# A change to a kernel

A Trainium2 kernel in raw Bass. Each change is traced through the code before it is run; then its result is given, and at the end why.

## The inputs

From the reference program:

~~~python
kernel_name = 'mk_flamingo_gated_d2_seqx_r8_fbb3c4'
~~~

The reference program's inputs, by name, type and shape:

~~~text
x: float32 [16, 128, 256]
ctx_2048: float32 [16, 128, 256]
g_xattn: float32 [2]
g_ffn: float32 [2]
L0_ffn_W_syn: float32 [1024, 256]
L0_ffn_b_syn: float32 [1024]
L0_ffn_W_out: float32 [256, 1024]
L0_ffn_b_out: float32 [256]
L0_ffn_gamma: float32 [256]
L0_ffn_beta: float32 [256]
L1_xattn_ssm_kernel: float32 [16, 256]
L1_xattn_D: float32 [16]
L1_ffn_gate_w: float32 [64, 256]
L1_ffn_w_gate_up: float32 [64, 352, 256]
L1_ffn_w_down: float32 [64, 256, 176]
L1_ffn_ws_gate_up: float32 [704, 256]
L1_ffn_ws_down: float32 [256, 352]
~~~

## The kernel

This version passes the check below. Parts that the changes do not touch are left out, as marked.

~~~python
import concourse.bass as bass
from concourse import mybir
from contextlib import ExitStack
def build(nc, x, ctxn, ctxT, ctxH, toep, gates_in, wsynT, woutT, bsyn, bout, gamma, beta, ssm_D,
          gateT, wexp, wd1, wsgu, wsd, out):
    f32, bf16, i32, u32 = mybir.dt.float32, mybir.dt.bfloat16, mybir.dt.int32, mybir.dt.uint32
    ALU = mybir.AluOpType
    ACT = mybir.ActivationFunctionType
    AX = mybir.AxisListType
    P = 128
    NT = 16
    D = 256
# ... lines 13 to 18 left out
    TOPK = 102
# ... lines 20 to 26 left out
    T = NT * P
    E = 64
    K = 6
    F = 176
    F1 = F - P
    GU = 368
    CAP = 256
    ROW = 272
    CT, CE, CW = D, D + 1, D + 1 + K
    FS = [(0, P), (P, P), (2 * P, 96)]
# ... lines 37 to 42 stand in the diff
    kv_rows = nc.dram_tensor("kv_rows", (EARLY_HEADS, P, 2 * NT * NCOL), f32, kind="Internal").ap()
    with ExitStack() as ctx:
        def sb(name, shape, dt=f32):
            return ctx.enter_context(nc.sbuf_tensor(name, shape, dt))
        def sem(name):
            return ctx.enter_context(nc.semaphore(name))
        X = sb("X", [P, NT, D])
        Z = sb("Z", [P, NT * N])
# ... lines 51 to 57 left out
        OT = H2[:, :, :].rearrange("p b (c d) -> p (b c) d", c=2).rearrange("p (l b) d -> p l b d", l=2)
# ... lines 59 to 79 left out
        ident = sb("ident", [P, P])
# ... lines 81 to 84 left out
        tg = sb("tg", [P, 4])
        stats = sb("stats", [P, NT, 6])
        eps2 = sb("eps2", [P, 2])
        mv = sb("mv", [P, NT, 2])
        mvt = sb("mvt", [P, NT, 2])
        rstd = sb("rstd", [P, NT])
# ... lines 91 to 112 left out
        H = Z[:, 0:NT * ROW].rearrange("p (t d) -> p t d", t=NT)
        back = [b.rearrange("p (t d) -> p t d", t=NT) for b in (qT[:, :, :, :].rearrange("p l b i -> p (l b i)"), Z[:, 0:NT * D])]
        H2f = H2[:, :, :].rearrange("p t d -> p (t d)")
        shid = H2f[:, 0:1536].rearrange("p (a c t) -> p a c t", a=2, c=3)
        ssil = H2f[:, 1536:3072].rearrange("p (a c t) -> p a c t", a=2, c=3)
# ... lines 118 to 139 stand in the diff
        tri = sb("tri", [P, P], bf16)
        trii = sb("trii", [E, E], bf16)
        ones = sb("ones", [P, P], bf16)
        iota_e = sb("iota_e", [P, E])
        iota_row = sb("iota_row", [P, E])
        pid = sb("pid", [P, 1])
        dump = sb("dump", [P, 1])
# ... lines 147 to 153 stand in the diff
        e6 = sb("e6", [P, 2, 2, K])
        den = sb("den", [P, 2, 2])
        mask = sb("mask", [P, 2, 2, E], bf16)
# ... lines 157 to 163 stand in the diff
        toki = sb("toki", [P, 8, 2], i32)
        cnt_f = sb("cnt_f", [E, P])
        nb_i = sb("nb_i", [E, P], i32)
        nb_j = sb("nb_j", [E, P], i32)
# ... lines 168 to 171 left out
        bvals = sb("bvals", [P, 3, P])
        rows_f = sb("rows_f", [P, 3, P])
        gidx = sb("gidx", [P, P], i32)
        gvalid = sb("gvalid", [P, P])
# ... lines 176 to 188 stand in the diff
        small_in = sem("small_in")
# ... lines 190 to 200 left out
        stats_done, var5_ready, rstd5_ready = sem("stats_done"), sem("var5_ready"), sem("rstd5_ready")
# ... lines 202 to 238 left out
        o3T_done = sem("o3T_done")
        x3_done = sem("x3_done")
        out_done = sem("out_done")
        v_step = sem("v_step")
        p_step = sem("p_step")
        l_step = sem("l_step")
        gate_in = sem("gate_in")
# ... lines 246 to 248 left out
        c_done = sem("c_done")
        wd1_zero = sem("wd1_zero")
        hid1_zero = sem("hid1_zero")
# ... lines 252 to 254 left out
        rT_ready = sem("rT_ready")
# ... lines 256 to 258 left out
        mask_ready = sem("mask_ready")
# ... lines 260 to 266 left out
        base_ready = sem("base_ready")
# ... lines 268 to 273 left out
        y_done = sem("y_done")
        y_ready = sem("y_ready")
        tok_ready = sem("tok_ready")
# ... lines 277 to 279 left out
        brow_done = sem("brow_done")
# ... lines 281 to 290 stand in the diff
        o_silu = sem("o_silu")
        o_hid = sem("o_hid")
        o_y = sem("o_y")
        o_yr = sem("o_yr")
# ... lines 295 to 301 stand in the diff
        xs_in = [sem(f"xs_in{s}") for s in range(4)]
# ... lines 303 to 305 left out
        def alone(eng, name):
            eng.sem_inc(tick[name], 1)
# ... lines 308 to 324 left out
        def _(sp):
# ... lines 326 to 380 left out
            def load_weights(e, s, done):
                sp.dma_start(w_sb[:, s, :], wexp[e]).then_inc(done, 16)
                sp.dma_start(wd1_sb[0:F1, s, :], wd1[e]).then_inc(done, 16)
            def load_rows(e, s):
                sp.dma_start(xs_sb[:, s].rearrange("p b d -> p (b d)"),
                             rows_v[e, 0:CAP, :].rearrange("(p b) d -> p (b d)", b=2)).then_inc(xs_in[s], 16)
# ... lines 387 to 390 left out
            sp.wait_ge(scattered, 16 * NT * K)
            for s in range(4):
                load_rows(s, s)
            with sp.Fori(1, E // 4) as i:
                for s in range(4):
                    e = 4 * i + s
                    sp.wait_ge(tok_ready, e - 3)
                    sp.wait_ge(y_done, e - 3)
# ... lines 399 to 417 stand in the diff
                             acc[0][c * 4 * P:(c + 1) * 4 * P, :].rearrange("(t p) d -> p t d", p=P)).then_inc(back_in[c], 16)
            for c in range(4):
                if c < 3:
                    sp.wait_ge(sum_done, c + 1)
                else:
                    sp.wait_ge(sum3_step, 2)
                sp.dma_start(out[4 * c:4 * c + 4].rearrange("t p d -> p t d"), X[:, 4 * c:4 * c + 4, :]).then_inc(out_done, 16)
            sp.wait_ge(out_done, 64)
        @block.gpsimd
        def _(pool):
# ... lines 428 to 433 left out
            pool.affine_select(out=ident[:, :], in_=ident[:, :], compare_op=ALU.not_equal, fill=1.0,
                               base=0, pattern=[[-1, P]], channel_multiplier=1)
            pool.iota(iota9[:, :], pattern=[[1, 9]], base=0, channel_multiplier=0,
                      allow_small_or_imprecise_dtypes=True).then_inc(consts, 1)
            def pow_input(c):
                pool.wait_ge(var_ready, c + 1)
                pool.tensor_tensor(rstd[:, 4 * c:4 * c + 4], mv[:, 4 * c:4 * c + 4, 1], neghalf[:, 0:4], ALU.pow).then_inc(rstd_ready, 1)
            pool.memset(tri[:, :], 1.0)
# ... lines 442 to 454 stand in the diff
            def pow_tile(t, ready, done):
                pool.wait_ge(ready, t + 1)
                alone(pool, "pool")
                pool.tensor_tensor(rstd[:, bass.ds(t, 1)], mv[:, t, 1:2], neghalf[:, 0:1], ALU.pow).then_inc(done, 1)
# ... lines 459 to 493 left out
            pool.iota(fill[:, :, CT:CT + 1], pattern=[[P, 2], [0, 1]], base=T, channel_multiplier=1,
                      allow_small_or_imprecise_dtypes=True).then_inc(c_done, 1)
            pool.wait_ge(c_done, 1)
            with pool.Fori(0, E) as i:
                pool.dma_start(rows_v[i, 0:CAP, :].rearrange("(p b) d -> p (b d)", b=2),
                               fill[:, :, :].rearrange("p b d -> p (b d)")).then_inc(filled, 16)
# ... lines 500 to 505 left out
            for h in range(EARLY_HEADS, NH):
                pool.wait_ge(conv_done, h - 1)
# ... lines 508 to 517 stand in the diff
            pool.wait_ge(filled, 16 * E)
            for i in range(NPAIR // 2):
                for par in range(2):
                    u = 2 * i + par
                    pool.wait_ge(slots_ready, u + 1)
                    for q in range(2):
                        for k in range(K):
                            pool.indirect_dma_start(
                                out=xs_rows[:, :],
                                out_offset=bass.IndirectOffsetOnAxis(ap=slot[:, 2 * u + q, k:k + 1], axis=0),
# ... lines 528 to 539 stand in the diff
                alone(pool, "pool")
                if not (first and g < 2):
                    pool.wait_ge(added[s % 2], 32 * turn)
                    alone(pool, "pool")
                for j in range(2):
                    pool.indirect_dma_start(
                        out=acc[s % 2][:, :], out_offset=bass.IndirectOffsetOnAxis(ap=toki[:, g, j:j + 1], axis=0),
                        in_=y_sb[:, s, j, :], in_offset=None, compute_op=ALU.add).then_inc(added[s % 2], 16)
            for g in range(8):
                add_rows(0, g, True)
# ... lines 550 to 570 stand in the diff
            pool.tensor_tensor(X[:, 12:16, :], X[:, 12:16, :], back[0][:, 12:16, :], ALU.add).then_inc(sum3_step, 1)
        @block.tensor
        def _(pe):
# ... lines 574 to 672 left out
            with pe.Fori(1, EARLY_HEADS // 2) as i:
                conv(2 * i, 0, i, False)
                conv(2 * i + 1, 1, i, False)
# ... lines 676 to 691 stand in the diff
                return pe.matmul(o, ones[:, :], macc[:, par, :], start=False, stop=True)
            def logits(u, par):
                pe.wait_ge(h_ready, u + 1)
# ... lines 695 to 734 stand in the diff
            pe.wait_ge(nb_ready, 1)
            pe.matmul(pT[1][:, 0:E], nb_b[:, :], trii[:, :], start=True, stop=True)
# ... lines 737 to 744 stand in the diff
# ... lines 745 to 792 left out
# ... lines 793 to 817 stand in the diff
                                (bet_b, beta, D), (D_b, ssm_D, NH)):
                act.dma_start(dst[:, :], bc(src, n)).then_inc(small_in, 16)
            act.wait_ge(small_in, 96)
            act.activation(tg[:, :], gates[:, :], ACT.Tanh).then_inc(tg_ready, 1)
# ... lines 822 to 841 left out
            for r in range(ROUNDS):
                act.wait_ge(thr_ready, r + 1)
                with act.Fori(NTD, NT) as t:
                    m = act.activation(ajunk[:, t - NTD, :], z[:, t, :], ACT.Sign, bias=nthr[:, bass.ds(t, 1)],
                                       accum_out=cnt[:, bass.ds(t, 1)])
# ... lines 847 to 858 left out
            def evac_hidden(b, par):
# ... lines 860 to 862 left out
                act.activation(hidT[:, par, :].rearrange("p (a n) -> p a n", a=2), psum[:, 2 + 2 * par:4 + 2 * par, :],
                               ACT.Copy).then_inc(hidT_ready, 1)
            def evac_q(b, par):
# ... lines 866 to 869 left out
                act.activation(qx[:, :, b, :, 3 + HD:WIDE], q[:, :, :, 0:3], ACT.Copy).then_inc(qT_ready, 1)
# ... lines 871 to 875 left out
# ... lines 876 to 882 stand in the diff
                    act.activation(e64[:, par, q], lg[:, par, q], ACT.Exp, bias=negmax[:, par, q:q + 1],
                                   accum_out=sum64[:, par, q:q + 1])
                    m = act.activation(e6[:, par, q], top8[:, par, q, 0:K], ACT.Exp, bias=negmax[:, par, q:q + 1])
                m.then_inc(exp_done, 1)
            def shared_silu(u, par):
                for c, (f0, fw) in enumerate(FS):
# ... lines 889 to 904 stand in the diff
                    act.wait_ge(guC_done, e - 1)
                act.activation(xT[:, par], pT[par][:, :].rearrange("p (k c) -> p k c", k=2), ACT.Copy).then_inc(xT_ready, 1)
            def silu(e, par, first):
# ... lines 908 to 910 left out
                act.activation(sil0[:, par], pA[par][:, 0:CAP], ACT.Silu).then_inc(silA_done, 1)
                act.wait_ge(guC_done, e + 1)
                act.activation(sil1[:, par], pC[par][0:F1, 0:CAP], ACT.Silu).then_inc(silC_done, 1)
# ... lines 914 to 920 left out
            with act.Fori(1, E // 2 - 1) as i:
# ... lines 922 to 924 left out
# ... lines 925 to 937 stand in the diff
            def link(ins):
                v["k"] += 1
                ins.then_inc(v_step, 1)
                dve.wait_ge(v_step, v["at"] + v["k"])
            def tiles(lo_, hi_, per, body):
                start = v["at"] + v["k"]
                with dve.Fori(lo_, hi_) as i:
                    v["at"], v["k"] = start + (i - lo_) * per, 0
                    body(i)
                    assert v["k"] == per, (v["k"], per)
                v["at"], v["k"] = start + (hi_ - lo_) * per, 0
# ... lines 949 to 1061 left out
            def count(t, at):
                return dve.tensor_scalar(junk[:, t, :], z[:, t, :], at[:, bass.ds(t, 1)], 0.0, ALU.is_ge, ALU.add,
                                         accum_out=cnt[:, bass.ds(t, 1)])
# ... lines 1065 to 1229 left out
                head(2 * i, 0)
# ... lines 1231 to 1241 stand in the diff
                    m = dve.bn_aggr(mvt[:, t, :], stats[:, t, :])
# ... lines 1243 to 1264 stand in the diff
                link(dve.tensor_copy(lg[:, par], r_log[par][:, 0:2 * E].rearrange("p (q e) -> p q e", q=2)))
                alone(dve, "dve")
                dve.max(top8[:, par, 0, :], lg[:, par, 0, :])
                link(dve.max(top8[:, par, 1, :], lg[:, par, 1, :]))
# ... lines 1269 to 1282 stand in the diff
                link(dve.scalar_tensor_tensor(den[:, :, 1], sum64[:, par], 1e-20, den[:, :, 0], ALU.mult, ALU.add))
                link(dve.reciprocal(den[:, :, 0], den[:, :, 1]))
                for q in range(2):
# ... lines 1286 to 1300 stand in the diff
                    dve.wait_ge(ssilu_done, 3 * u + c + 1)
                    dve.tensor_tensor(shid[0:fw, par, c], ssil[0:fw, par, c], s_up[c][0:fw, CAP:2 * CAP], ALU.mult).then_inc(shid_ready, 1)
# ... lines 1303 to 1326 stand in the diff
            link(dve.tensor_scalar(nb_i[:, :], cnt_f[:, :], float(-(CAP + 1 - P)), 0.0, ALU.add, ALU.max))
            link(dve.tensor_scalar(nb_j[:, :], nb_i[:, :], 7, None, ALU.logical_shift_right))
# ... lines 1329 to 1337 left out
            link(dve.tensor_scalar(ov_s[:, 6:7], ov_s[:, 4:5], ov_s[:, 5:6], float(CAP), ALU.add, ALU.add))
            link(dve.tensor_scalar(ov_s[:, 8:9], ov_s[:, 2:3], -1.0, 0.0, ALU.add, ALU.max))
            link(dve.tensor_tensor(ov_s[:, 7:8], ov_s[:, 8:9], ov_s[:, 5:6], ALU.add))
            for r, c in enumerate((6, 7, 1)):
# ... lines 1342 to 1348 stand in the diff
            link(dve.tensor_tensor(gpad[:, :], gpad[:, :], gvalid[:, :], ALU.mult))
# ... lines 1350 to 1362 stand in the diff
                dve.wait_ge(xs_in[s], 16 * (2 * i + g // 4) + 16)
                for j in range(2):
                    dve.scalar_tensor_tensor(wsel[:, s, j, :], xs_sb[:, s, j, CE:CE + K], iota_e[:, bass.ds(e, 1)],
                                             xs_sb[:, s, j, CW:CW + K], ALU.is_equal, ALU.mult, accum_out=wtok[:, g, j:j + 1])
                dve.tensor_copy(toki[:, g, :], xs_sb[:, s, :, CT]).then_inc(tok_ready, 1)
            def expert_hidden(e, par, first):
                if not first:
                    dve.wait_ge(y_done, e - 1)
# ... lines 1371 to 1373 left out
                dve.tensor_tensor(hid1[0:F1, par], sil1[:, par], pC[par][64:64 + F1, 0:CAP], ALU.mult).then_inc(xhid_ready, 1)
# ... lines 1375 to 1397 left out
                        weigh(i, g - 2, False)
# ... lines 1399 to 1423 stand in the diff
            for c in range(3):
                xc = X[:, 4 * c:4 * c + 4, :]
                dve.wait_ge(back_in[c], 16)
                dve.tensor_tensor(xc, xc, back[0][:, 4 * c:4 * c + 4, :], ALU.add).then_inc(sum_done, 1)
# ... lines 1428 to 1473 left out
~~~

## The check

Each version is built for the chip and then run in the instruction-level simulator with its race detector on. The run must end, and the outputs must be finite and agree with the reference within bounds. A version can fail by a data race, a semaphore race, a deadlock, NaN or inf, wrong values, a read of memory that it has not written, or a refusal by the build. The simulator fills memory that was never written with NaN and refuses most reads of bytes that still belong to an earlier tile. The race detector takes semaphore waits and drains, with what follows from them, as order. Queue order serves between TensorE's matmuls and transposes, except in the row-tile case below; on another engine it does not order a compute instruction's write after an earlier compute instruction's read, whatever the distance. It also counts as data races, when nothing orders them, two engines on one PSUM bank and 32-partition quadrant, reads included; two matmuls from different row tiles of one tiling mode into one bank and quadrant; and two Pool instructions in which different Q7 cores both read or both write the same 16 partitions, the cores being counted from each operand's start partition. A wait on an engine's compute instruction covers its earlier compute instructions. Most reads of SBUF or PSUM bytes last written under another tensor's name are refused, padding included.

## Change 1, to the kernel above

~~~diff
--- before.py
+++ after.py
@@ -37,6 +37,8 @@
     FSH = 352
     MAXB = 96
     NPAIR = NT // 2
+    TAKEN = -3e38
+    LAG = 4
     xs_rows = nc.dram_tensor("xs_rows", (E * T + P, ROW), f32, kind="Internal").ap()
     rows_v = xs_rows[0:E * T, :].rearrange("(e c) d -> e c d", c=T)
     acc = [nc.dram_tensor(f"acc{i}", (T + 2 * P, D), f32, kind="Internal").ap() for i in range(2)]
@@ -118,22 +120,20 @@
         sil0 = H2f[:, 3072:3584].rearrange("p (a t) -> p a t", a=2)
         sil1 = H2f[0:F1, 3584:4096].rearrange("p (a t) -> p a t", a=2)
         qTf = qT[:, :, :, :].rearrange("p l b i -> p (l b i)")
-        hid0 = qTf[:, 0:512].rearrange("p (a t) -> p a t", a=2)
-        hid1 = qTf[:, 512:1024].rearrange("p (a t) -> p a t", a=2)
         xs_sb = Z[:, 8448:8448 + 8 * ROW].rearrange("p (a b d) -> p a b d", a=4, b=2)
         w_sb = Z[:, 10624:10624 + 4 * (2 * GU + D)].rearrange("p (a f) -> p a f", a=4)
-        xT = qTf[:, 2176:2176 + 1024].rearrange("p (a k t) -> p a k t", a=2, k=2)
+        xTs = qTf.rearrange("p (u k t) -> p u k t", u=NPAIR, k=2)
+        xT = xTs[:, 0:2]
         wtf = wt[:, :, :].rearrange("p a n -> p (a n)")
         wsgu_sb = wtf[:, 0:2 * 2 * FSH].rearrange("p (k f) -> p k f", k=2)
         wgu_sb = w_sb[:, :, 0:2 * GU].rearrange("p a (k f) -> p a k f", k=2)
         wd0_sb = w_sb[:, :, 2 * GU:2 * GU + D]
         wd1_sb = wtf[:, 1408:1408 + 4 * D].rearrange("p (a d) -> p a d", a=4)
         hidf = hidden[:, :, :].rearrange("p a n -> p (a n)")
-        oh = hidf[:, 0:4 * K * E].rearrange("p (a q k e) -> p a q k e", a=2, q=2, k=K)
+        hid0 = hidf[:, 0:512].rearrange("p (a t) -> p a t", a=2)
+        hid1 = hidf[:, 512:1024].rearrange("p (a t) -> p a t", a=2)
         hidTf = hidT[:, :, :].rearrange("p a n -> p (a n)")
-        prod = hidTf[:, 0:2 * K * E].rearrange("p (q k e) -> p q k e", q=2, k=K)
         y_sb = hidTf.rearrange("p (a b d) -> p a b d", a=4, b=2)
-        hst = hidTf[:, 1024:1024 + 4 * D].rearrange("p (a q d) -> p a q d", a=2, q=2)
         fill = sb("fill", [P, 2, ROW])
         wsd_sb = sb("wsd_sb", [P, 3, D])
         gate_sb = sb("gate_sb", [P, 2, E])
@@ -147,7 +147,8 @@
         lg = sb("lg", [P, 2, 2, E])
         top8 = sb("top8", [P, 2, 2, 8])
         idx8 = sb("idx8", [P, 2, 2, 8], u32)
-        idxf = sb("idxf", [P, 2, 2, 8])
+        top6 = sb("top6", [P, 2, 2, 8])
+        lgr = sb("lgr", [P, 2, 2, E])
         negmax = sb("negmax", [P, 2, 2])
         e64 = sb("e64", [P, 2, 2, E])
         sum64 = sb("sum64", [P, 2, 2])
@@ -157,7 +158,7 @@
         macc = sb("macc", [P, 2, E], bf16)
         msum = sb("msum", [P, E], bf16)
         posr = sb("posr", [P, 2, E])
-        slotf = sb("slotf", [P, 2, K])
+        slotf = sb("slotf", [P, 2, 8])
         slot = sb("slot", [P, NT, K], i32)
         wsel = sb("wsel", [P, 4, 2, K])
         wtok = sb("wtok", [P, 8, 2])
@@ -176,13 +177,14 @@
         gpad = sb("gpad", [P, P])
         eb_i = sb("eb_i", [1, 2, P], i32)
         nov_i = sb("nov_i", [P, 1], i32)
-        gcol = sb("gcol", [P, 1], i32)
+        nov_j = sb("nov_j", [P, 1], i32)
+        gcol = sb("gcol", [P, 2], i32)
         ovcol = sb("ovcol", [P, 2])
         psum = ctx.enter_context(nc.psum_tensor("psum", [P, 8, 512], f32))
         banks = [psum[:, i, :] for i in range(8)]
         pT, pA, pC, pY = banks[0:2], banks[2:4], banks[4:6], banks[6:8]
-        r_turn, r_log = banks[0], [banks[1], banks[7]]
-        s_up, s_y = banks[2:5], banks[5:7]
+        r_turn, r_rank, r_log = banks[0], banks[1], banks[6:8]
+        s_up, s_y = banks[2:5], banks[5]
         junk = qT[:, :, :, :].rearrange("p l b i -> p (l b i)").bitcast(bf16).rearrange("p (t n) -> p t n", n=N)
         ajunk = hh[:, :, :].rearrange("p a n -> p (a n)").bitcast(bf16).rearrange("p (t n) -> p t n", n=N)
         x_in = [sem(f"x_in{c}") for c in range(4)]
@@ -281,10 +283,11 @@
         ov_ready = sem("ov_ready")
         padded = sem("padded")
         gcol_ready = sem("gcol_ready")
-        o_w = sem("o_w")
+        o_w = [sem("o_w0"), sem("o_w1")]
         o_col = sem("o_col")
         o_tok = sem("o_tok")
-        o_x = sem("o_x")
+        o_x = [sem("o_x0"), sem("o_x1")]
+        o_free = sem("o_free")
         o_T = sem("o_T")
         o_Tr = sem("o_Tr")
         o_gu = sem("o_gu")
@@ -295,7 +298,8 @@
         o_add = sem("o_add")
         zeroed = sem("zeroed")
         sum_done = sem("sum_done")
-        sum3_step, early_in = sem("sum3_step"), sem("early_in")
+        sum3_step = sem("sum3_step")
+        early_in = [sem(f"early_in{c}") for c in range(4)]
         back_in = [sem(f"back_in{c}") for c in range(4)]
         added = [sem(f"added{q}") for q in range(2)]
         w_in = [sem(f"w_in{s}") for s in range(4)]
@@ -399,19 +403,25 @@
                     load_rows(e, s)
                     load_weights(e, s, w_in[s])
             sp.wait_ge(ov_ready, 1)
-            sp.wait_ge(tok_ready, E - 3)
-            sp.wait_ge(y_done, E - 3)
-            n = sp.value_load(nov_i[0:1, 0:1], min_val=1, max_val=MAXB)
+            sp.wait_ge(tok_ready, E - 2)
+            sp.wait_ge(y_done, E - 2)
+            n = sp.value_load(nov_i[0:1, 0:1], min_val=1, max_val=MAXB // 2)
             with sp.Fori(0, n) as b:
-                e = sp.value_load(eb_i[0:1, 0, bass.ds(b, 1)], min_val=0, max_val=E - 1)
-                row = sp.value_load(eb_i[0:1, 1, bass.ds(b, 1)], min_val=0, max_val=E * T - P)
-                sp.wait_ge(o_yr, b + 1)
-                alone(sp, "sp")
-                sp.dma_start(xs_sb[:, 0, 0, :], xs_rows[bass.ds(row, P), :]).then_inc(o_x, 16)
-                load_weights(e, 0, o_w)
-            sp.wait_ge(o_yr, n + 1)
+                for j in range(2):
+                    e = sp.value_load(eb_i[0:1, 0, bass.ds(2 * b + j, 1)], min_val=0, max_val=E - 1)
+                    row = sp.value_load(eb_i[0:1, 1, bass.ds(2 * b + j, 1)], min_val=0, max_val=E * T)
+                    if j == 0:
+                        sp.wait_ge(o_yr, 2 * b + 1)
+                        alone(sp, "sp")
+                    sp.dma_start(xs_sb[:, j, 0, :], xs_rows[bass.ds(row, P), :]).then_inc(o_x[j], 16)
+                    load_weights(e, j, o_w[j])
+            sp.wait_ge(added[1], 32 * (E // 2))
+            for c in range(4):
+                sp.dma_start(back[1][:, 4 * c:4 * c + 4, :],
+                             acc[1][c * 4 * P:(c + 1) * 4 * P, :].rearrange("(t p) d -> p t d", p=P)).then_inc(early_in[c], 16)
+            sp.wait_ge(o_yr, 2 * n + 1)
             alone(sp, "sp")
-            sp.wait_ge(o_add, 16 * n)
+            sp.wait_ge(o_add, 32 * n)
             alone(sp, "sp")
             for c in range(4):
                 sp.dma_start(back[0][:, 4 * c:4 * c + 4, :],
@@ -442,13 +452,14 @@
             pool.memset(trii[:, :], 1.0)
             pool.memset(ones[:, :], 1.0)
             pool.memset(macc[:, 0, :], 0.0)
+            pool.memset(top6[:, :, :, :], -TAKEN)
             pool.memset(fill[:, :, :], 0.0).then_inc(p_step, 1)
             pool.wait_ge(p_step, 2)
             pool.affine_select(out=tri[:, :], in_=tri[:, :], compare_op=ALU.is_gt, fill=0.0,
                                base=0, pattern=[[1, P]], channel_multiplier=-1)
             pool.affine_select(out=trii[:, :], in_=trii[:, :], compare_op=ALU.is_ge, fill=0.0,
                                base=0, pattern=[[1, E]], channel_multiplier=-1)
-            for t_, base, pat, cm in ((iota_e, 0, [[1, E]], 0), (iota_row, 0, [[T, E]], 0), (pid, 0, [[0, 1]], 1),
+            for t_, base, pat, cm in ((iota_e, 0, [[1, E]], 0), (iota_row, 1, [[T, E]], 0), (pid, 0, [[0, 1]], 1),
                                       (dump, E * T, [[0, 1]], 1)):
                 pool.iota(t_[:, :], pattern=pat, base=base, channel_multiplier=cm, allow_small_or_imprecise_dtypes=True)
             pow_input(0)
@@ -508,10 +519,10 @@
                 products(h, kv[:, h % 2])
             pool.wait_ge(o_done, NT)
             pool.memset(wd1_sb[:, :, :], 0.0).then_inc(wd1_zero, 1)
+            pool.memset(hid1[:, :, :], 0.0).then_inc(hid1_zero, 1)
             pool.wait_ge(prod_done, NH)
             pool.iota(H[:, :, CT:CT + 1], pattern=[[P, NT], [0, 1]], base=0, channel_multiplier=1, allow_small_or_imprecise_dtypes=True)
             pool.memset(H[:, :, CW + K:ROW], 0.0).then_inc(c_done, 1)
-            pool.memset(hid1[:, :, :], 0.0).then_inc(hid1_zero, 1)
             for g in range(4):
                 pool.wait_ge(var5_ready, g + 1)
                 pool.tensor_tensor(rstd[:, 4 * g:4 * g + 4], mv[:, 4 * g:4 * g + 4, 1], neghalf[:, 0:4], ALU.pow).then_inc(rstd5_ready, 1)
@@ -528,12 +539,15 @@
                                 in_=H[:, 2 * u + q, :], in_offset=None).then_inc(scattered, 16)
             pool.wait_ge(ov_ready, 1)
             pool.wait_ge(scattered, 16 * NT * K)
-            n = pool.value_load(nov_i[0:1, 0:1], min_val=1, max_val=MAXB)
+            n = pool.value_load(nov_i[0:1, 0:1], min_val=1, max_val=MAXB // 2)
             with pool.Fori(0, n) as b:
                 pool.wait_ge(gcol_ready, b + 1)
                 alone(pool, "pool")
-                pool.indirect_dma_start(out=xs_rows[:, :], out_offset=bass.IndirectOffsetOnAxis(ap=gcol[:, 0:1], axis=0),
-                                        in_=fill[:, 0, :], in_offset=None).then_inc(padded, 16)
+                for j in range(2):
+                    pool.indirect_dma_start(out=xs_rows[:, :], out_offset=bass.IndirectOffsetOnAxis(ap=gcol[:, j:j + 1], axis=0),
+                                            in_=fill[:, j, :], in_offset=None).then_inc(padded, 16)
+                    pool.wait_ge(padded, 32 * b + 16 * j + 16)
+                    alone(pool, "pool")
             def add_rows(i, g, first):
                 e, s, turn = 8 * i + g, g % 4, 4 * i + g // 2
                 pool.wait_ge(y_ready, e + 1)
@@ -550,21 +564,19 @@
             with pool.Fori(1, E // 8) as i:
                 for g in range(8):
                     add_rows(i, g, False)
-            pool.wait_ge(o_w, 32)
-            pool.wait_ge(o_w, 32)
-            pool.wait_ge(added[1], 32 * (E // 2))
-            pool.dma_start(back[1][:, :, :], acc[1][0:T, :].rearrange("(t p) d -> p t d", p=P)).then_inc(early_in, 16)
             pool.wait_ge(added[0], 32 * (E // 2))
             with pool.Fori(0, n) as b:
-                pool.wait_ge(o_yr, b + 2)
-                alone(pool, "pool")
-                pool.indirect_dma_start(
-                    out=acc[0][:, :], out_offset=bass.IndirectOffsetOnAxis(ap=toki[:, 0, 0:1], axis=0),
-                    in_=y_sb[:, 0, 0, :], in_offset=None, compute_op=ALU.add).then_inc(o_add, 16)
-                pool.wait_ge(o_add, 16 * b + 16)
-                alone(pool, "pool")
+                for j in range(2):
+                    pool.wait_ge(o_yr, 2 * b + j + 2)
+                    alone(pool, "pool")
+                    pool.indirect_dma_start(
+                        out=acc[0][:, :], out_offset=bass.IndirectOffsetOnAxis(ap=toki[:, j, 0:1], axis=0),
+                        in_=y_sb[:, j, 0, :], in_offset=None, compute_op=ALU.add).then_inc(o_add, 16)
+                    pool.wait_ge(o_add, 32 * b + 16 * j + 16)
+                    alone(pool, "pool")
+                pool.sem_inc(o_free, 1)
             pool.wait_ge(base_ready, NPAIR)
-            pool.wait_ge(early_in, 16)
+            pool.wait_ge(early_in[3], 16)
             pool.tensor_tensor(X[:, 12:16, :], X[:, 12:16, :], back[1][:, 12:16, :], ALU.add).then_inc(sum3_step, 1)
             pool.wait_ge(sum3_step, 1)
             pool.wait_ge(back_in[3], 16)
@@ -676,16 +688,15 @@
             for h in range(EARLY_HEADS, NH):
                 conv(h, h % 2, h // 2, False, True)
             pe.wait_ge(o3_ready, NH)
-            for b in range(NT):
-                if b >= 4:
-                    pe.wait_ge(x3_done, b - 3)
-                for l in range(2):
-                    m = pe.transpose(psum[:, b % 4, l * P:(l + 1) * P], OT[:, l, b, :], ident[:, :])
-                m.then_inc(o3T_done, 1)
-            pe.wait_ge(x3_done, NT)
-            pe.wait_ge(gate_in, 16)
+            def x3_turn(g):
+                for b in range(4 * g, 4 * g + 4):
+                    if b >= 4:
+                        pe.wait_ge(x3_done, b - 3)
+                    for l in range(2):
+                        m = pe.transpose(psum[:, 2 + b % 4, l * P:(l + 1) * P], OT[:, l, b, :], ident[:, :])
+                    m.then_inc(o3T_done, 1)
             def rank_tile(par, q):
-                o = r_log[par][:, 2 * E + E * q:2 * E + E * q + E]
+                o = r_rank[:, E * q:E * q + E]
                 pe.matmul(o, tri[:, :], mask[:, par, q, :], start=True, stop=False)
                 if q == 1:
                     pe.matmul(o, ones[:, :], mask[:, par, 0, :], start=False, stop=False)
@@ -695,40 +706,48 @@
                 for q in range(2):
                     for k in range(2):
                         m = pe.transpose(r_turn[:, k * CAP + q * P:k * CAP + (q + 1) * P],
-                                         hst[:, par, q, k * P:(k + 1) * P], ident[:, :])
+                                         H[:, 2 * u + q, k * P:(k + 1) * P], ident[:, :])
                 m.then_inc(rT_full, 1)
                 pe.wait_ge(rT_ready, u + 1)
                 for q in range(2):
                     for k in range(2):
-                        m = pe.matmul(r_log[par][:, E * q:E * q + E], xT[:, par, k, q * P:(q + 1) * P],
+                        m = pe.matmul(r_log[par][:, E * q:E * q + E], xTs[:, u, k, q * P:(q + 1) * P],
                                       gate_sb[:, k, :], start=(k == 0), stop=(k == 1))
                 m.then_inc(logits_done, 1)
-            def rank_and_share(u, par):
+            def ranks(u, par):
                 pe.wait_ge(mask_ready, u + 1)
                 rank_tile(par, 0)
                 rank_tile(par, 1).then_inc(rank_done, 1)
+            def shared(u, par):
                 for c, (f0, fw) in enumerate(FS):
                     for g in range(2):
                         for k in range(2):
                             m = pe.matmul(s_up[c][0:fw, g * CAP:(g + 1) * CAP],
                                           wsgu_sb[:, k, g * FSH + f0:g * FSH + f0 + fw],
-                                          xT[:, par, k, :], start=(k == 0), stop=(k == 1))
+                                          xTs[:, u, k, :], start=(k == 0), stop=(k == 1))
                     m.then_inc(sgu_done, 1)
                 pe.wait_ge(shid_ready, 3 * u + 3)
+                if u:
+                    pe.wait_ge(base_ready, u)
                 for j in range(2):
                     for c, (f0, fw) in enumerate(FS):
-                        m = pe.matmul(s_y[par][:, j * D:(j + 1) * D], shid[0:fw, par, c, j * P:(j + 1) * P],
+                        m = pe.matmul(s_y[:, j * D:(j + 1) * D], shid[0:fw, par, c, j * P:(j + 1) * P],
                                       wsd_sb[0:fw, c, :], start=(c == 0), stop=(c == 2))
                 m.then_inc(sy_done, 1)
+            x3_turn(0)
+            x3_turn(1)
+            pe.wait_ge(gate_in, 16)
+            logits(0, 0)
+            x3_turn(2)
+            logits(1, 1)
+            x3_turn(3)
             pe.wait_ge(ws_in, 48)
-            logits(0, 0)
-            with pe.Fori(0, NPAIR // 2 - 1) as i:
-                for par in range(2):
-                    logits(2 * i + par + 1, 1 - par)
-                    rank_and_share(2 * i + par, par)
-            logits(NPAIR - 1, 1)
-            rank_and_share(NPAIR - 2, 0)
-            rank_and_share(NPAIR - 1, 1)
+            for u in range(NPAIR):
+                ranks(u, u % 2)
+                if u + 2 < NPAIR:
+                    logits(u + 2, u % 2)
+                if u >= LAG:
+                    shared(u - LAG, (u - LAG) % 2)
             pe.wait_ge(slots_ready, NPAIR)
             pe.matmul(pT[0][0:E, 0:P], macc[:, 0, :], ones[:, :], start=True, stop=True)
             pe.matmul(pT[0][:, P:P + E], ones[:, :], macc[:, 0, :], start=True, stop=True).then_inc(load_done, 1)
@@ -737,8 +756,10 @@
             pe.matmul(pT[1][:, E:2 * E], nb_b[:, :], tri[0:E, 0:E], start=True, stop=True).then_inc(ov_done, 1)
             pe.wait_ge(bval_ready, 1)
             for v in range(3):
-                m = pe.matmul(pY[0][:, v * P:(v + 1) * P], bvals[:, v, :], ident[:, :], start=True, stop=True)
+                m = pe.matmul(banks[7][:, v * P:(v + 1) * P], bvals[:, v, :], ident[:, :], start=True, stop=True)
             m.then_inc(brow_done, 1)
+            for u in range(NPAIR - LAG, NPAIR):
+                shared(u, u % 2)
             pe.wait_ge(ov_ready, 1)
             def transposes(i, s, first):
                 e, par = 4 * i + s, s % 2
@@ -793,25 +814,28 @@
             up(E // 4 - 1, 3, False)
             down(E // 4 - 1, 2)
             down(E // 4 - 1, 3)
-            n = pe.value_load(nov_i[0:1, 0:1], min_val=1, max_val=MAXB)
+            n = pe.value_load(nov_i[0:1, 0:1], min_val=1, max_val=MAXB // 2)
             with pe.Fori(0, n) as b:
-                pe.wait_ge(o_x, 16 * b + 16)
-                for k in range(2):
-                    m = pe.transpose(pT[0][:, k * P:(k + 1) * P], xs_sb[:, 0, 0, k * P:(k + 1) * P], ident[:, :])
-                m.then_inc(o_T, 1)
-                pe.wait_ge(o_w, 32 * b + 32)
-                pe.wait_ge(o_Tr, b + 1)
-                for g in range(2):
+                for j in range(2):
+                    pe.wait_ge(o_x[j], 16 * b + 16)
                     for k in range(2):
-                        pe.matmul(pA[0][:, g * P:(g + 1) * P], wgu_sb[:, 0, k, g * P:(g + 1) * P],
-                                  xT[:, 0, k, 0:P], start=(k == 0), stop=(k == 1))
-                for k in range(2):
-                    m = pe.matmul(pC[0][0:GU - 2 * P, 0:P], wgu_sb[:, 0, k, 2 * P:GU],
-                                  xT[:, 0, k, 0:P], start=(k == 0), stop=(k == 1))
-                m.then_inc(o_gu, 1)
-                pe.wait_ge(o_hid, b + 1)
-                pe.matmul(pY[0][:, 0:D], hid0[:, 0, 0:P], wd0_sb[:, 0, :], start=True, stop=False)
-                pe.matmul(pY[0][:, 0:D], hid1[:, 0, 0:P], wd1_sb[:, 0, :], start=False, stop=True).then_inc(o_y, 1)
+                        m = pe.transpose(pT[j][:, k * P:(k + 1) * P], xs_sb[:, j, 0, k * P:(k + 1) * P], ident[:, :])
+                    m.then_inc(o_T, 1)
+                for j in range(2):
+                    pe.wait_ge(o_w[j], 32 * b + 32)
+                    pe.wait_ge(o_Tr, 2 * b + j + 1)
+                    for g in range(2):
+                        for k in range(2):
+                            pe.matmul(pA[j][:, g * P:(g + 1) * P], wgu_sb[:, j, k, g * P:(g + 1) * P],
+                                      xT[:, j, k, 0:P], start=(k == 0), stop=(k == 1))
+                    for k in range(2):
+                        m = pe.matmul(pC[j][0:GU - 2 * P, 0:P], wgu_sb[:, j, k, 2 * P:GU],
+                                      xT[:, j, k, 0:P], start=(k == 0), stop=(k == 1))
+                    m.then_inc(o_gu, 1)
+                for j in range(2):
+                    pe.wait_ge(o_hid, 2 * b + j + 1)
+                    pe.matmul(pY[j][:, 0:D], hid0[:, j, 0:P], wd0_sb[:, j, :], start=True, stop=False)
+                    pe.matmul(pY[j][:, 0:D], hid1[:, j, 0:P], wd1_sb[:, j, :], start=False, stop=True).then_inc(o_y, 1)
         @block.scalar
         def _(act):
             for dst, src, n in ((gates, gates_in, 4), (bsyn_b, bsyn, N), (bout_b, bout, D), (gam_b, gamma, D),
@@ -876,7 +900,7 @@
             pipeline(act, -1, NT + 2, second_block)
             def evac_x(u, par):
                 act.wait_ge(rT_full, u + 1)
-                act.activation(xT[:, par], r_turn[:, :].rearrange("p (k c) -> p k c", k=2), ACT.Copy).then_inc(rT_ready, 1)
+                act.activation(xTs[:, u], r_turn[:, :].rearrange("p (k c) -> p k c", k=2), ACT.Copy).then_inc(rT_ready, 1)
             def exponents(u, par):
                 act.wait_ge(negmax_ready, u + 1)
                 for q in range(2):
@@ -889,16 +913,15 @@
                     act.wait_ge(sgu_done, 3 * u + c + 1)
                     act.activation(ssil[0:fw, par, c], s_up[c][0:fw, 0:CAP], ACT.Silu).then_inc(ssilu_done, 1)
             evac_x(0, 0)
-            exponents(0, 0)
-            with act.Fori(0, NPAIR // 2 - 1) as i:
-                for par in range(2):
-                    evac_x(2 * i + par + 1, 1 - par)
-                    shared_silu(2 * i + par, par)
-                    exponents(2 * i + par + 1, 1 - par)
-            evac_x(NPAIR - 1, 1)
-            shared_silu(NPAIR - 2, 0)
-            exponents(NPAIR - 1, 1)
-            shared_silu(NPAIR - 1, 1)
+            evac_x(1, 1)
+            for u in range(NPAIR):
+                exponents(u, u % 2)
+                if u + 2 < NPAIR:
+                    evac_x(u + 2, u % 2)
+                if u >= LAG:
+                    shared_silu(u - LAG, (u - LAG) % 2)
+            for u in range(NPAIR - LAG, NPAIR):
+                shared_silu(u, u % 2)
             def evac(e, par, first):
                 act.wait_ge(xT_full, e + 1)
                 if not first:
@@ -925,13 +948,15 @@
                 silu(2 * i + 2, 0, False)
             silu(E - 1, 1, False)
             act.wait_ge(ov_ready, 1)
-            n = act.value_load(nov_i[0:1, 0:1], min_val=1, max_val=MAXB)
+            n = act.value_load(nov_i[0:1, 0:1], min_val=1, max_val=MAXB // 2)
             with act.Fori(0, n) as b:
-                act.wait_ge(o_T, b + 1)
-                act.activation(xT[:, 0, :, 0:P], pT[0][:, 0:CAP].rearrange("p (k c) -> p k c", k=2), ACT.Copy).then_inc(o_Tr, 1)
-                act.wait_ge(o_gu, b + 1)
-                act.activation(sil0[:, 0, 0:P], pA[0][:, 0:P], ACT.Silu)
-                act.activation(sil1[:, 0, 0:P], pC[0][0:F1, 0:P], ACT.Silu).then_inc(o_silu, 1)
+                for j in range(2):
+                    act.wait_ge(o_T, 2 * b + j + 1)
+                    act.activation(xT[:, j, :, 0:P], pT[j][:, 0:CAP].rearrange("p (k c) -> p k c", k=2), ACT.Copy).then_inc(o_Tr, 1)
+                for j in range(2):
+                    act.wait_ge(o_gu, 2 * b + j + 1)
+                    act.activation(sil0[:, j, 0:P], pA[j][:, 0:P], ACT.Silu)
+                    act.activation(sil1[:, j, 0:P], pC[j][0:F1, 0:P], ACT.Silu).then_inc(o_silu, 1)
         @block.vector
         def _(dve):
             v = {"at": 0, "k": 0}
@@ -1231,11 +1256,14 @@
             head(NH - 1, 1)
             two(NH - 1, 1)
             one(NH - 1, 1)
-            def x3_stats(b):
-                dve.wait_ge(x3_done, b + 1)
-                alone(dve, "dve")
-                dve.bn_stats(stats[:, b, :], X[:, b, :]).then_inc(stats_done, 1)
-            def x3_moments(g):
+            def x3(g):
+                for b in range(4 * g, 4 * g + 4):
+                    dve.wait_ge(o3T_done, b + 1)
+                    dve.scalar_tensor_tensor(X[:, b, :], psum[:, 2 + b % 4, 0:D], tg[:, 2:3], X[:, b, :], ALU.mult, ALU.add).then_inc(x3_done, 1)
+                for b in range(4 * g, 4 * g + 4):
+                    dve.wait_ge(x3_done, b + 1)
+                    alone(dve, "dve")
+                    dve.bn_stats(stats[:, b, :], X[:, b, :]).then_inc(stats_done, 1)
                 dve.wait_ge(stats_done, 4 * g + 4)
                 alone(dve, "dve")
                 for t in range(4 * g, 4 * g + 4):
@@ -1243,22 +1271,10 @@
                 link(m)
                 dve.tensor_tensor(mv[:, 4 * g:4 * g + 4, :], mvt[:, 4 * g:4 * g + 4, :], eps2[:, None, :].to_broadcast([P, 4, 2]),
                                   ALU.add).then_inc(var5_ready, 1)
-            for b in range(NT):
-                dve.wait_ge(o3T_done, b + 1)
-                dve.scalar_tensor_tensor(X[:, b, :], psum[:, b % 4, 0:D], tg[:, 2:3], X[:, b, :], ALU.mult, ALU.add).then_inc(x3_done, 1)
-                if b:
-                    x3_stats(b - 1)
-                if b % 4 == 0 and b:
-                    x3_moments(b // 4 - 1)
-            x3_stats(NT - 1)
-            x3_moments(3)
-            dve.wait_ge(rstd5_ready, 1)
-            dve.wait_ge(c_done, 2)
-            LINKS = 22
-            def normalise(u, par):
-                for q in range(2):
-                    dve.tensor_scalar(hst[:, par, q, :], X[:, 2 * u + q, :], mv[:, 2 * u + q, 0:1], rstd[:, bass.ds(2 * u + q, 1)], ALU.subtract, ALU.mult)
-                    m = dve.tensor_scalar(H[:, 2 * u + q, 0:D], X[:, 2 * u + q, :], mv[:, 2 * u + q, 0:1], rstd[:, bass.ds(2 * u + q, 1)], ALU.subtract, ALU.mult)
+            def normalise(u):
+                dve.wait_ge(rstd5_ready, u // 2 + 1)
+                for t in range(2 * u, 2 * u + 2):
+                    m = dve.tensor_scalar(H[:, t, 0:D], X[:, t, :], mv[:, t, 0:1], rstd[:, t:t + 1], ALU.subtract, ALU.mult)
                 m.then_inc(h_ready, 1)
             def choose(u, par):
                 dve.wait_ge(logits_done, u + 1)
@@ -1269,14 +1285,13 @@
                 dve.tensor_scalar(negmax[:, par, :], top8[:, par, :, 0], -1.0, None, ALU.mult).then_inc(negmax_ready, 1)
                 dve.max_index(idx8[:, par, 0, :], top8[:, par, 0, :], lg[:, par, 0, :])
                 link(dve.max_index(idx8[:, par, 1, :], top8[:, par, 1, :], lg[:, par, 1, :]))
-                link(dve.tensor_copy(idxf[:, par], idx8[:, par]))
+                link(dve.tensor_copy(top6[:, par, :, 0:K], top8[:, par, :, 0:K]))
+                alone(dve, "dve")
+                dve.match_replace(lgr[:, par, 0, :], top6[:, par, 0, :], lg[:, par, 0, :], TAKEN)
+                link(dve.match_replace(lgr[:, par, 1, :], top6[:, par, 1, :], lg[:, par, 1, :], TAKEN))
+                dve.tensor_scalar(mask[:, par], lgr[:, par], TAKEN, None, ALU.is_equal).then_inc(mask_ready, 1)
                 for q in range(2):
-                    dve.tensor_copy(H[:, 2 * u + q, CE:CE + K], idxf[:, par, q, 0:K])
-                for q in range(2):
-                    m = dve.tensor_tensor(oh[:, par, q], iota_e[:, None, :].to_broadcast([P, K, E]),
-                                          idxf[:, par, q, 0:K, None].to_broadcast([P, K, E]), ALU.is_equal)
-                link(m)
-                dve.tensor_reduce(mask[:, par], oh[:, par].rearrange("p q k e -> p q e k"), AX.X, ALU.max).then_inc(mask_ready, 1)
+                    dve.tensor_copy(H[:, 2 * u + q, CE:CE + K], idx8[:, par, q, 0:K])
             def place(u, par):
                 dve.wait_ge(exp_done, u + 1)
                 link(dve.tensor_reduce(den[:, :, 0], e6[:, par], AX.X, ALU.add))
@@ -1286,15 +1301,15 @@
                     dve.tensor_scalar(H[:, 2 * u + q, CW:CW + K], e6[:, par, q, :], den[:, q, 0:1], tg[:, 3:4], ALU.mult, ALU.mult)
                 dve.wait_ge(rank_done, u + 1)
                 dve.tensor_tensor(msum[:, :], mask[:, par, 0, :], mask[:, par, 1, :], ALU.add)
-                link(dve.tensor_tensor(posr[:, :, :], r_log[par][:, 2 * E:4 * E].rearrange("p (q e) -> p q e", q=2),
+                link(dve.tensor_tensor(posr[:, :, :], r_rank[:, 0:2 * E].rearrange("p (q e) -> p q e", q=2),
                                        iota_row[:, None, :].to_broadcast([P, 2, E]), ALU.add))
                 dve.tensor_tensor(macc[:, 1 - par, :], macc[:, par, :], msum[:, :], ALU.add)
+                link(dve.tensor_tensor(posr[:, :, :], posr[:, :, :], mask[:, par], ALU.mult))
+                alone(dve, "dve")
+                dve.max(slotf[:, 0, :], posr[:, 0, :])
+                link(dve.max(slotf[:, 1, :], posr[:, 1, :]))
                 for q in range(2):
-                    m = dve.tensor_tensor(prod[:, q], oh[:, par, q], posr[:, q, None, :].to_broadcast([P, K, E]), ALU.mult)
-                link(m)
-                link(dve.tensor_reduce(slotf[:, :, :], prod[:, :, :, :], AX.X, ALU.add))
-                for q in range(2):
-                    m = dve.tensor_copy(slot[:, 2 * u + q, :], slotf[:, q, :])
+                    m = dve.tensor_scalar(slot[:, 2 * u + q, :], slotf[:, q, 0:K], -1.0, None, ALU.add)
                 m.then_inc(slots_ready, 1)
             def shared_hidden(u, par):
                 for c, (f0, fw) in enumerate(FS):
@@ -1303,24 +1318,26 @@
             def shared_out(u, par):
                 dve.wait_ge(sy_done, u + 1)
                 for j in range(2):
-                    m = dve.scalar_tensor_tensor(X[:, 2 * u + j, :], s_y[par][:, j * D:(j + 1) * D], tg[:, 3:4], X[:, 2 * u + j, :], ALU.mult, ALU.add)
+                    m = dve.scalar_tensor_tensor(X[:, 2 * u + j, :], s_y[:, j * D:(j + 1) * D], tg[:, 3:4], X[:, 2 * u + j, :], ALU.mult, ALU.add)
                 m.then_inc(base_ready, 1)
-            def route_pair(i, last):
-                for par in range(2):
-                    u = 2 * i + par
-                    place(u, par)
-                    if not last:
-                        normalise(u + 2, par)
-                    shared_hidden(u, par)
-                    if not (last and par):
-                        choose(u + 1, 1 - par)
-                    shared_out(u, par)
-            normalise(0, 0)
-            normalise(1, 1)
-            choose(0, 0)
-            dve.wait_ge(rstd5_ready, 4)
-            tiles(0, NPAIR // 2 - 1, LINKS, lambda i: route_pair(i, False))
-            route_pair(NPAIR // 2 - 1, True)
+            x3(0)
+            x3(1)
+            dve.wait_ge(c_done, 2)
+            normalise(0)
+            normalise(1)
+            x3(2)
+            for u in range(NPAIR):
+                choose(u, u % 2)
+                if u == 0:
+                    x3(3)
+                if u > LAG:
+                    shared_out(u - LAG - 1, (u - LAG - 1) % 2)
+                if u + 2 < NPAIR:
+                    normalise(u + 2)
+                place(u, u % 2)
+                if u >= LAG:
+                    shared_hidden(u - LAG, (u - LAG) % 2)
+            shared_out(NPAIR - LAG - 1, (NPAIR - LAG - 1) % 2)
             dve.wait_ge(load_done, 1)
             link(dve.tensor_copy(cnt_f[:, :], pT[0][0:E, 0:P]))
             dve.tensor_copy(ov_c[:, 0, :], pT[0][:, P:P + E])
@@ -1342,7 +1359,7 @@
                 m = dve.tensor_scalar(bvals[:, r, :], ident[:, :], 0.0, ov_s[:, c:c + 1], ALU.mult, ALU.add)
             m.then_inc(bval_ready, 1)
             dve.wait_ge(brow_done, 1)
-            link(dve.tensor_copy(rows_f[:, :, :], pY[0][:, 0:3 * P].rearrange("p (v b) -> p v b", v=3)))
+            link(dve.tensor_copy(rows_f[:, :, :], banks[7][:, 0:3 * P].rearrange("p (v b) -> p v b", v=3)))
             link(dve.tensor_scalar(rows_f[:, 0, :], rows_f[:, 0, :], pid[:, 0:1], None, ALU.add))
             dve.tensor_tensor(gvalid[:, :], rows_f[:, 0, :], rows_f[:, 1, :], ALU.is_le)
             link(dve.tensor_scalar(gpad[:, :], rows_f[:, 0, :], dump[:, 0:1], -1.0, ALU.subtract, ALU.mult))
@@ -1350,13 +1367,18 @@
             link(dve.tensor_tensor(gidx[:, :], gpad[:, :], rows_f[:, 0, :], ALU.add))
             dve.tensor_copy(eb_i[:, 0, :], rows_f[0:1, 2, :])
             dve.tensor_copy(eb_i[:, 1, :], rows_f[0:1, 0, :])
-            dve.tensor_scalar(nov_i[:, :], pT[1][:, E - 1:E], 1.0, None, ALU.max).then_inc(ov_ready, 1)
+            link(dve.tensor_scalar(nov_j[:, :], pT[1][:, E - 1:E], 1.0, 1.0, ALU.max, ALU.add))
+            dve.tensor_scalar(nov_i[:, :], nov_j[:, :], 1, None, ALU.logical_shift_right).then_inc(ov_ready, 1)
             dve.wait_ge(ov_ready, 1)
-            n = dve.value_load(nov_i[0:1, 0:1], min_val=1, max_val=MAXB)
-            dve.memset(ovcol[:, 1:2], 0.0).then_inc(o_yr, 1)
+            n = dve.value_load(nov_i[0:1, 0:1], min_val=1, max_val=MAXB // 2)
+            for u in range(NPAIR - LAG, NPAIR):
+                shared_hidden(u, u % 2)
+                shared_out(u, u % 2)
+            dve.memset(ovcol[:, 0:1], 0.0).then_inc(o_yr, 1)
+            dve.memset(ovcol[:, 1:2], 0.0).then_inc(o_free, 1)
             with dve.Fori(0, n) as b:
-                dve.tensor_copy(gcol[:, :], gidx[:, bass.ds(b, 1)]).then_inc(gcol_ready, 1)
-                dve.wait_ge(padded, 16 * b + 16)
+                dve.tensor_copy(gcol[:, :], gidx[:, bass.ds(2 * b, 2)]).then_inc(gcol_ready, 1)
+                dve.wait_ge(padded, 32 * b + 32)
                 alone(dve, "dve")
             def weights(i, g):
                 e, s = 8 * i + g, g % 4
@@ -1399,25 +1421,28 @@
             expert_hidden(E - 1, 1, False)
             weigh(E // 8 - 1, 6, False)
             weigh(E // 8 - 1, 7, False)
-            dve.wait_ge(added[0], 32 * (E // 2))
+            dve.wait_ge(added[0], 32 * (E // 2) - 32)
+            dve.wait_ge(added[1], 32 * (E // 2) - 32)
             with dve.Fori(0, n) as b:
-                dve.tensor_copy(ovcol[:, 0:1], rows_f[:, 2, bass.ds(b, 1)]).then_inc(o_col, 1)
-                dve.wait_ge(o_x, 16 * b + 16)
+                dve.tensor_copy(ovcol[:, :], rows_f[:, 2, bass.ds(2 * b, 2)]).then_inc(o_col, 1)
                 dve.wait_ge(o_col, b + 1)
-                alone(dve, "dve")
-                dve.scalar_tensor_tensor(wsel[:, 0, 0, :], xs_sb[:, 0, 0, CE:CE + K], ovcol[:, 0:1],
-                                         xs_sb[:, 0, 0, CW:CW + K], ALU.is_equal, ALU.mult, accum_out=wtok[:, 0, 0:1])
-                dve.tensor_copy(toki[:, 0, 0:1], xs_sb[:, 0, 0, CT:CT + 1]).then_inc(o_tok, 1)
-                dve.wait_ge(o_silu, b + 1)
-                dve.tensor_tensor(hid0[:, 0, 0:P], sil0[:, 0, 0:P], pA[0][:, P:2 * P], ALU.mult)
-                dve.tensor_tensor(hid1[0:F1, 0, 0:P], sil1[:, 0, 0:P], pC[0][64:64 + F1, 0:P], ALU.mult).then_inc(o_hid, 1)
-                dve.wait_ge(o_tok, b + 1)
-                dve.wait_ge(o_y, b + 1)
-                dve.tensor_scalar(y_sb[:, 0, 0, :], pY[0][:, 0:D], wtok[:, 0, 0:1], None, ALU.mult).then_inc(o_yr, 1)
-                dve.wait_ge(o_add, 16 * b + 16)
-                alone(dve, "dve")
-            dve.wait_ge(early_in, 16)
+                for j in range(2):
+                    dve.wait_ge(o_x[j], 16 * b + 16)
+                    dve.wait_ge(o_free, b + 1)
+                    alone(dve, "dve")
+                    dve.scalar_tensor_tensor(wsel[:, j, 0, :], xs_sb[:, j, 0, CE:CE + K], ovcol[:, j:j + 1],
+                                             xs_sb[:, j, 0, CW:CW + K], ALU.is_equal, ALU.mult, accum_out=wtok[:, j, 0:1])
+                    dve.tensor_copy(toki[:, j, 0:1], xs_sb[:, j, 0, CT:CT + 1]).then_inc(o_tok, 1)
+                for j in range(2):
+                    dve.wait_ge(o_silu, 2 * b + j + 1)
+                    dve.tensor_tensor(hid0[:, j, 0:P], sil0[:, j, 0:P], pA[j][:, P:2 * P], ALU.mult)
+                    dve.tensor_tensor(hid1[0:F1, j, 0:P], sil1[:, j, 0:P], pC[j][64:64 + F1, 0:P], ALU.mult).then_inc(o_hid, 1)
+                for j in range(2):
+                    dve.wait_ge(o_tok, 2 * b + j + 1)
+                    dve.wait_ge(o_y, 2 * b + j + 1)
+                    dve.tensor_scalar(y_sb[:, j, 0, :], pY[j][:, 0:D], wtok[:, j, 0:1], None, ALU.mult).then_inc(o_yr, 1)
             for c in range(3):
+                dve.wait_ge(early_in[c], 16)
                 xc = X[:, 4 * c:4 * c + 4, :]
                 m = dve.tensor_tensor(xc, xc, back[1][:, 4 * c:4 * c + 4, :], ALU.add)
             link(m)
~~~

### Trace

1. Hunks in order.
- Constants: TAKEN and LAG=4.
- Views: hid0 and hid1 move from qT to `hidden`; xTs spans qT, xT is its first two pairs; oh, prod and hst go.
- Tiles: top6, lgr, nov_j; slotf is 8 wide, gcol 2 wide.
- PSUM: r_rank is bank 1, r_log banks 6 and 7, s_up 2-4, s_y bank 5 alone.
- Semaphores: o_w and o_x become pairs, early_in four, o_free is new.
- SP: overflow blocks two per trip; early load of back[1] moves here.
- Pool: top6 memset, iota_row base 1, hid1 memset earlier, paired padding and adds.
- PE: x3 turns in banks 2-5 mixed with logits; shared lags four pairs; brow in bank 7; last four shared calls after brow; paired overflow.
- ACT: the same lag and pairing.
- DVE: match_replace mask, max for slots, lagged shared_out, last four after ov_ready; paired overflow.

2. Sizes. xTs is 8·2·256 = 4096 columns, exactly qT's. hid0 and hid1 take columns 0:1024 of `hidden`, where oh formerly took 1536. Both fit.

3. Does the mask select six experts? top6 columns 6:8 hold +3e38, set by Pool; `dve.wait_ge(c_done, 2)` covers that memset. Six real maxima are replaced by -3e38, and is_equal with the same fp32 constant gives ones. `mask` has a separate output tile, and each match_replace follows a link. The order of slots within a row no longer follows CE order, but every slot of a token receives the same whole row of H, so the permutation is harmless. posr is at least 1 on chosen experts because of base 1, zero elsewhere; `-1.0` restores it. Values stay near 131072, below 2^24.

4. Can the early schedule lock? PE: x3_turn(0), x3_turn(1), logits(0). DVE: x3(0), x3(1), normalise(0), normalise(1). b=4 waits x3_done 1, b=7 waits 4, all supplied by x3(0). logits(0) needs h_ready 1, supplied, and rT_ready 1 from ACT. x3(2) then needs x3_turn(2), after logits(0). logits(1) needs h_ready 2, given before x3(2). choose(0) needs logits_done 1; x3(3) needs x3_turn(3), after logits(1). The chain advances.

5. Middle trip u=5. PE ranks(5) waits mask_ready 6; DVE choose(5) gives it, then shared_out(0) needs sy_done 1, which PE issued in trip 4. normalise(7) releases logits(7). place(5) needs exp_done 6 and rank_done 6. shared(1) waits shid_ready 6 and base_ready 1, both met. r_rank: ranks(5) overwrites bank 1 after mask_ready 6, which is later on DVE than place(4)'s read. r_log[1]: logits(7) follows choose(5)'s copy through the same wait. r_turn is protected by `rT_ready`. x3's last reads of banks 2-5 precede mask_ready 5, before shared(0). No cycle or conflict appears.

6. Tail of routing. The last loop trip emits shared(3); DVE's extra shared_out(3) gives base_ready 4. PE issues load, ov, brow, then shared(4) to shared(7), and DVE runs shared_hidden and shared_out for 4 to 7 after ov_ready. shared(7) waits shid_ready 24 and base_ready 7. Its last matmul writes bank 5 and raises sy_done to 8. DVE then reads `s_y[:, j * D:(j + 1) * D]`, bank 5, and raises base_ready to 8. No deadlock.

7. Who next writes bank 5? pC is banks 4:6, so pC[1] is bank 5, written by up for expert 1. After shared(7) PE executes `pe.wait_ge(ov_ready, 1)`. Formerly ov_ready followed every shared_out on DVE; now `.then_inc(ov_ready, 1)` precedes the last four, so this wait says nothing about shared_out(7). Is another path available?
- xT_ready 2 comes from ACT's evac(1), whose shared_silu(7) precedes it; it follows sgu_done, not DVE's bank-5 read.
- xs_in follows `scattered`, itself following slots_ready 8, also earlier than shared_out(7).
- Expert 0's hidden instruction on DVE is later than shared_out(7), and xhid_ready would order PE behind it. The printed end runs up(3), then down(2), down(3): up is one ahead of down. By that pattern up(1) comes before down(0), so expert 0's xhid_ready is not yet awaited. A two-buffer guard first matters for expert 2.
- base_ready 8 is awaited by Pool just before the final X add, far later; PE's printed waits reach only 7.
PE's first up calls are in left-out lines, unchanged by the diff, so their exact waits cannot be quoted. In the older layout, bank 5 served even pairs and was read by shared_out(6) before place(7), and everything before ov_ready, so that text needed no guard at expert 1.

8. Consequence. PE writing bank 5 and DVE reading it in the same quadrants has no visible ordering. The Trainium skill's PSUM page asks for a semaphore by bank and quadrant between engines, whatever the columns. Slow scatters may separate them in time, but a happens-before detector reports it regardless. Banks 2-4 do not share the trouble: shid_ready 24 covers DVE's last reads and, through ssilu_done, ACT's. Bank 7's brow read precedes ov_ready and is safe before down(1).

9. Overflow semaphores. o_yr starts at 1; trip b raises it by 2. SP waits 2b+1, so slots 0 and 1 of xs, w and wd1 are finished with. Trip 0 also needs `tok_ready, E - 2` and y_done E-2: experts 60 and 61, slots 0 and 1. o_w[j] gains 32 a trip, o_x[j] 16. o_add reaches 32b+16 then 32b+32, serialised. o_free has two incrementers, DVE's memset and Pool; Pool's first comes after o_yr from DVE, which passed o_free 1, so no ambiguous increment. added[0] at 992 closes slot 0 and added[1] at 992 slot 1, as each later turn waits for 32·turn.

10. Odd block count. The second block of the last trip may lie past the real count; its expert must be at most 63 and its row at most E·T. ov_s is computed in left-out lines, so this cannot be settled. back[0] waits o_yr 2n+1 and o_add 32n, closing the xT overlap. back[1] is Z 0:4096, below xs_sb at 8448, and the H sources were already scattered.

11. hid1's memset moved earlier, behind `o_done, NT` like wd1's. The last reader of `hidden` is in left-out lines; its transposes feed the products that the wt matmuls need, so an order is plausible though unquoted.

12. Weighing. The foremost fault is the first write of pC[1] against DVE's read of s_y in shared_out(7): moving ov_ready forward removed the only visible order. It would be met before the overflow loop. An unseen wait could rescue it, and the odd tail is a lesser doubt. Forecast: a data race on PSUM bank 5.

Verdict before the run: it fails with a data race (chance of passing: 36 in 100).

### Result

The version passed the check. It also gave the right result on a Trainium2 chip.

## Why change 1 passed

A near version failed with a data race:

~~~text
PsumBankConflict: PSUM bank conflict (core 0): PE WRITE(psum) and the earlier DVE READ(psum) both use PSUM bank 1, partitions 0-31, and nothing orders them: the earlier instruction is DVE instruction #872 and engine PE is only synchronized with DVE instructions through #865.
Prior Instruction I-5113 : DVE TensorTensor out=[dt.float32@posr_set:[[128, 128], [1, 128]]] in=[dt.float32@psum_set+640:[[4096, 128], [1, 128]], dt.float32@iota_row_set:[[64, 128], [0, 2], [1, 64]]] op=AluOpType.add  update:S[v_step]++1
[cut]
~~~

From that version to this one (the hunks that bear on the fault; 2 others are left out):

~~~diff
--- before.py
+++ after.py
@@ -184,6 +184,6 @@
         banks = [psum[:, i, :] for i in range(8)]
         pT, pA, pC, pY = banks[0:2], banks[2:4], banks[4:6], banks[6:8]
-        r_turn, r_log = banks[0], [banks[1], banks[7]]
-        s_up, s_y = banks[2:5], banks[5:7]
+        r_turn, r_rank, r_log = banks[0], banks[1], banks[6:8]
+        s_up, s_y = banks[2:5], banks[5]
         junk = qT[:, :, :, :].rearrange("p l b i -> p (l b i)").bitcast(bf16).rearrange("p (t n) -> p t n", n=N)
         ajunk = hh[:, :, :].rearrange("p a n -> p (a n)").bitcast(bf16).rearrange("p (t n) -> p t n", n=N)
@@ -697,5 +697,5 @@
                     m.then_inc(o3T_done, 1)
             def rank_tile(par, q):
-                o = r_log[par][:, 2 * E + E * q:2 * E + E * q + E]
+                o = r_rank[:, E * q:E * q + E]
                 pe.matmul(o, tri[:, :], mask[:, par, q, :], start=True, stop=False)
                 if q == 1:
@@ -1300,5 +1302,5 @@
                 dve.wait_ge(rank_done, u + 1)
                 dve.tensor_tensor(msum[:, :], mask[:, par, 0, :], mask[:, par, 1, :], ALU.add)
-                link(dve.tensor_tensor(posr[:, :, :], r_log[par][:, 2 * E:4 * E].rearrange("p (q e) -> p q e", q=2),
+                link(dve.tensor_tensor(posr[:, :, :], r_rank[:, 0:2 * E].rearrange("p (q e) -> p q e", q=2),
                                        iota_row[:, None, :].to_broadcast([P, 2, E]), ALU.add))
                 dve.tensor_tensor(macc[:, 1 - par, :], macc[:, par, :], msum[:, :], ALU.add)
~~~

The easiest place to break is the early logits. PE runs `ranks(u, u % 2)` and then `logits(u + 2, u % 2)`, the same parity. DVE runs `normalise(u + 2)` before `place(u, u % 2)`, so h_ready does not cover the rank read in place(u).

In the near version, ranks and logits of one parity shared a bank: `r_log[par][:, 2 * E + E * q:...]`. The message's `psum_set+640` is bank 1 at column 128, that is 2·E, and the DVE TensorTensor into posr is place's read. The PE write is likely a matmul of logits(u+2) into bank 1. The gap from #865 to #872 fits: seven compute instructions run from normalise's last one to the posr add, if waits are not counted.

Here `r_turn, r_rank, r_log = banks[0], banks[1], banks[6:8]` separates them. logits(u+2) overwrites only what choose(u) copied before mask_ready u+1, which ranks(u) awaited. ranks(u+1) writes bank 1 after mask_ready u+2, which choose(u+1) gives after place(u).

The deciding rule is in the message and the Trainium skill's PSUM page: two engines on one bank and quadrant need an order, even at other columns. The skill page makes it a chip error too; the near version on a chip is not run.

The trace in hindsight. Step 7 went wrong, and step 8 built the verdict on it. Step 5 had already closed the near version's fault correctly: rank bank through mask_ready, logits bank through choose's copy.

Step 7 is right that `ov_ready` now precedes shared_out(7). It then assumed "up(1) comes before down(0)" with no wait that reaches DVE's later work, by extending the printed tail `up(E // 4 - 1, 3, False)`, `down(E // 4 - 1, 2)` to first trips whose lines are left out. The pass shows that the checker found the bank 5 accesses ordered; which wait orders them is not printed, so the fault named there is absent for an unseen reason. What the printed code did show is that the verdict could not rest there: step 7 itself said the exact waits cannot be quoted, yet step 8 went on to "a happens-before detector reports it regardless". The recount of step 9 holds: 62 for SP, 992 for each `added`.

To carry over. When a software pipeline issues a later stage's matmuls before the consumer of the current stage has read, check every PSUM bank the two stages share, by bank and quadrant rather than by column, against the consumer's real instruction order. An order that depends on unprinted waits should stay an open doubt, not become the verdict.
